# A change to a kernel

A Trainium2 kernel in raw Bass. Each change is traced through the code before it is run; then its result is given, and at the end why.

## The inputs

From the reference program:

~~~python
kernel_name = 'mk_vit_tower_d1_tok_img768_r4_5d4c5c'
~~~

The reference program's inputs, by name, type and shape:

~~~text
x: float32 [16, 3, 112, 112]
L0_tok_conv1_w: float32 [64, 3, 3, 3]
L0_tok_conv1_b: float32 [64]
L0_tok_gn1_g: float32 [64]
L0_tok_gn1_b: float32 [64]
L0_tok_rconv1_w: float32 [64, 64, 3, 3]
L0_tok_rconv1_b: float32 [64]
L0_tok_gn2_g: float32 [64]
L0_tok_gn2_b: float32 [64]
L0_tok_rconv2_w: float32 [64, 64, 3, 3]
L0_tok_rconv2_b: float32 [64]
L0_tok_proj_w: float32 [192, 64, 16, 16]
L0_tok_proj_b: float32 [192]
L0_tok_row_emb: float32 [256, 192]
L0_tok_col_emb: float32 [256, 192]
L0_attn_Wqkv: float32 [192, 576]
L0_attn_bqkv: float32 [576]
L0_attn_Wproj: float32 [192, 192]
L0_attn_bproj: float32 [192]
L0_ffn_gumbel_weights: float32 [3]
L0_ffn_n1l_g: float32 [192]
L0_ffn_n1l_b: float32 [192]
L0_ffn_n1s_g: float32 [192]
L0_ffn_n1s_b: float32 [192]
L0_ffn_w_qkv: float32 [192, 576]
L0_ffn_w_proj: float32 [192, 192]
L0_ffn_b_proj: float32 [192]
L0_ffn_n2l_g: float32 [192]
L0_ffn_n2l_b: float32 [192]
L0_ffn_n2s_g: float32 [192]
L0_ffn_n2s_b: float32 [192]
L0_ffn_w_fc1: float32 [192, 768]
L0_ffn_b_fc1: float32 [768]
L0_ffn_w_fc2: float32 [768, 192]
L0_ffn_b_fc2: float32 [192]
~~~

## The kernel

This version passes the check below. Parts that the changes do not touch are left out, as marked.

~~~python
# ... lines 1 to 6 stand in the diff
B, C, P, CH, E = 16, 3, 16, 64, 192
HP = 7
ROWS = B * HP
NPAT = ROWS * HP
SL, WD = 9, 18
PAD = SL * WD
HALF = 8 * P
U = 8
Q = 4
UNITS = NPAT // U
GU = 14
GROUPS = UNITS // GU
G = GU * U
FU = E // U
RUN = (U - 1) * PAD + 8 * WD + P
PLANE = (NPAT + 2 * U + 1) * PAD
KA, KC = 72, 108
WS = 64.0
# ... lines 25 to 35 stand in the diff
    def did(self, ins):
        ins.then_inc(self.sem, 1)
        self.at = self.at + 1
    def wait(self):
        self.eng.wait_ge(self.sem, self.at)
def build_front(nc, a, emb, xs, ts, wrd):
    scr = nc.dram_tensor("x_planes", (12, PLANE), F16)
    wlod = nc.dram_tensor("w_lo", (128, HALF * E), F16)
    with ExitStack() as ctx:
        def sb(name, shape, dt=F32):
            return ctx.enter_context(nc.sbuf_tensor("sb_" + name, shape, dt))
        def sem(name):
            return ctx.enter_context(nc.semaphore(name))
        WALL = (HALF + 2 * WCH) * E
        wall = sb("wall", [128, WALL], F16)
        whi = wall[:, 0:HALF * E].rearrange("p (n e) -> p n e", e=E)
        wlo = wall[:, HALF * E:WALL].rearrange("p (b n e) -> p b n e", b=2, e=E)
        arena = sb("arena", [128, 2, 2 * G * HALF], F16)
# ... lines 54 to 63 stand in the diff
        N1, N2 = (0, 1), (2, 3)
        wide = (Q, Q, U, U)
        bn6 = [sb(f"bn6_{s}", [128, w, 6]) for s, w in enumerate(wide)]
        ms = [sb(f"ms_{s}", [128, 2, w, 2]) for s, w in enumerate(wide)]
        msq = [sb(f"msq_{s}", [128, w, 2]) for s, w in enumerate(wide)]
        mst = [sb(f"mst_{s}", [128, 2, w]) for s, w in enumerate(wide)]
        tmp = [sb(f"tmp_{s}", [128, 5, w]) for s, w in enumerate(wide)]
        gsc = [sb(f"gsc_{s}", [128, w]) for s, w in enumerate(wide)]
        gsh = [sb(f"gsh_{s}", [128, w]) for s, w in enumerate(wide)]
        wid = sb("wid", [128, 2, 3, U])
# ... lines 74 to 80 stand in the diff
        tc_ = [b1f[:, i * COL:(i + 1) * COL].rearrange("p (t n) -> p t n", n=DENSE) for i in range(NTC)]
        tbias = b1f[:, NTC * COL:NTC * COL + 2 * DENSE].rearrange("p (e n) -> p e n", e=2)
        WR = C * P * P
        wr = [f32q[0:E // 2, 0:WR + 1], g2f[0:E // 2, :, :].rearrange("p a b -> p (a b)")[:, 0:WR + 1]]
        b0, b1 = arena[:, 0, :], arena[:, 1, :]
        n = 2 * C * 7 * 256
        xt = b0[0:ROWS, 0:n].bitcast(F32).rearrange("p (c w n) -> p c w n", c=C, w=7)
        xhl = b0[0:ROWS, n:n + 12 * 7 * PAD].rearrange("p (q n) -> p q n", q=12)
        n += 12 * 7 * PAD
        fws = b0[:, n:n + 1536].rearrange("p (h t m) -> p h t m", h=2, t=6)
        n += 1536
        tws = b0[:, n:n + 2 * TR].rearrange("p (h m) -> p h m", h=2)
        n += 2 * TR
        w1hl = b0[0:KC, n:n + 256].rearrange("p (h m) -> p h m", h=2)
        n += 256
        zt = b0[0:12, n:n + U * PAD]
        wlst = b1[:, 0:HALF * E].rearrange("p (n e) -> p n e", n=HALF)
        stage = [f32q[:, :], b1[:, HALF * E:HALF * E + 2 * U * DENSE].bitcast(F32)]
# ... lines 99 to 106 stand in the diff
        xsd = xsm[:, 168:231].rearrange("p (k n) -> p k n", k=3)
        rc = [[ctx.enter_context(nc.psum_tensor(f"rc{i}{q}", [128, 512], F32)) for q in range(2)] for i in range(2)]
        c1 = [ctx.enter_context(nc.psum_tensor(f"c1_{q}", [128, 512], F32)) for q in range(2)]
        pj = ctx.enter_context(nc.psum_tensor("pj", [128, 512], F32))
        st = ctx.enter_context(nc.psum_tensor("st", [128, 512], F32))
        s_wld, s_xld, s_wprep, s_w1s = sem("weights_loaded"), sem("x_loaded"), sem("weights_prepared"), sem("w1_placed")
        s_cst, s_xvar, s_xstd, s_xz, s_xhl, s_xch = (sem("constants"), sem("x_var"), sem("x_std"), sem("x_zeroed"),
                                               sem("x_split"), sem("x_chain"))
        s_scr, s_zero, s_padz = sem("x_stored"), sem("zero_tile"), sem("pads_zeroed")
# ... lines 116 to 119 left out
        s_ts = [sem(f"t_stored{i}") for i in range(2)]
        s_wst = sem("w_lo_stored")
        s_wch = [sem(f"w_chunk{i}") for i in range(2)]
        s_im = [sem(f"im_loaded{i}") for i in range(2)]
        s_c1, s_rc = sem("conv1_done"), sem("rconv_done")
# ... lines 125 to 130 stand in the diff
        s_tc, s_tb = [sem(f"fold_colour{i}") for i in range(NTC)], sem("fold_bias")
        s_tcd, s_wz, s_wr = sem("colour_summed"), sem("wr_sums"), sem("wr_stored")
        block = ctx.enter_context(nc.Block())
        def over_groups(eng, group):
            group(0, 0, True)
            with eng.Fori(0, (GROUPS - 1) // 2) as i:
                group(2 * i + 1, 1, False)
                group(2 * i + 2, 0, False)
        def slot2(j, p, q, old):
            return (2 * GU + 2 * p + q - 3) * Q if old else j * U * 2 + (2 * p + q - 3) * Q
        def over_units(eng, g, pair, first):
            pair(g * GU, 0, first)
            with eng.Fori(1, GU // 2) as j:
                pair(g * GU + 2 * j, j, False)
# ... lines 145 to 151 stand in the diff
            sp.dma_start(grp[:, :], a["grp"]).then_inc(s_wld, 16)
            def load_proj(n, p):
                sp.dma_start(stage[p], a["proj"][:, bass.ds(n * (U * DENSE), U * DENSE)]).then_inc(s_pld[p], 16)
            load_proj(0, 0)
            load_proj(1, 1)
            sp.dma_start(xt, a["x"].rearrange("c p w n -> p c w n")).then_inc(s_xld, 16)
            sp.wait_ge(s_wprep, W_READY)
            sp.dma_start(w1s[0:KA, :], w1hl[0:KA, 0, :]).then_inc(s_w1s, 16)
            sp.dma_start(w1s[KA:KC, :], w1hl[KA:KC, 1, :]).then_inc(s_w1s, 16)
            def fold_io(i, p, last):
# ... lines 162 to 166 left out
                sp.dma_start(bass.AP(tensor=ts.tensor, offset=n * (U * TR * DENSE),
                                     ap=[[DENSE, TR], [TR * DENSE, U], [1, DENSE]]),
# ... lines 169 to 180 left out
            for n, k in ((NPAT, U), (NPAT + U, U), (NPAT + 2 * U, 1)):
                sp.dma_start(bass.AP(tensor=scr, offset=n * PAD, ap=[[PLANE, 12], [1, k * PAD]]),
                             zt[:, 0:k * PAD]).then_inc(s_scr, 16)
            def load_im(u, p):
                for kx in range(3):
                    sp.dma_start(im[p][24 * kx:24 * kx + 24, 0:RUN],
                                 bass.AP(tensor=scr, offset=u * (U * PAD) + kx,
                                         ap=[[PLANE, 12], [WD, 2], [1, RUN]])).then_inc(s_im[p], 16)
                    sp.dma_start(im[p][KA + 12 * kx:KA + 12 * kx + 12, 0:RUN],
                                 bass.AP(tensor=scr, offset=u * (U * PAD) + kx,
                                         ap=[[PLANE, 6], [WD, 2], [1, RUN]])).then_inc(s_im[p], 16)
# ... lines 192 to 194 left out
            sp.wait_ge(s_scr, 16 * 8)
            load_im(0, 0)
            load_im(1, 1)
            for p in range(2):
# ... lines 199 to 205 stand in the diff
                             wlod.ap()[:, CHS[c] * E:(CHS[c] + CHN[c]) * E]).then_inc(s_wch[c % 2], 16)
            def group(g, b, first):
                if not first:
                    sp.wait_ge(s_wst, 16)
                for j in range(GU // 2):
                    for p in range(2):
# ... lines 212 to 222 stand in the diff
                for half in range(2):
                    n = 27 * half + 9 * c
                    sp.dma_start(tc_[m % NTC][:, 9 * half:9 * half + 9, :].rearrange("p t n -> p (t n)"),
                                 ts[e * (E // 2):(e + 1) * (E // 2), n:n + 9, :].rearrange("e t n -> e (t n)")
# ... lines 227 to 229 left out
            load_chunk(GROUPS, 0)
            load_chunk(GROUPS, 1)
            for e in range(2):
                sp.dma_start(tbias[:, e, :], ts[e * (E // 2):(e + 1) * (E // 2), TR - 1, :]).then_inc(s_tb, 16)
            for m in range(4):
                load_colour(m)
            load_chunk(GROUPS, 2)
            load_colour(4)
            load_chunk(GROUPS, 3)
            sp.wait_ge(s_tcd, 1)
            load_colour(5)
            for c in range(4, NCH):
                load_chunk(GROUPS, c)
            sp.wait_ge(s_tcd, C)
# ... lines 244 to 251 stand in the diff
            gp = nc.gpsimd
            gp.memset(half_neg[:, :], -0.5).then_inc(s_cst, 1)
            gp.memset(half_pos[:, :], 0.5).then_inc(s_cst, 1)
            gp.memset(zeros[:, :], 0.0).then_inc(s_cst, 1)
# ... lines 256 to 260 left out
            def norm(stage_, s, n):
                w = wide[s]
                ch = Chain(pool, s_pch[stage_], n * 6)
                mean, sq, (t1, t2, t3, t4, t5) = mst[s][:, 0, :], mst[s][:, 1, :], (tmp[s][:, k, :] for k in range(5))
                bias, gam, bet = (wid[:, stage_, k, 0:w] for k in range(3))
                pool.wait_ge(s_rd[stage_], n + 2)
                ch.did(gp.tensor_tensor(t1, mean, mean, ALU.mult))
                ch.did(gp.tensor_tensor(t2, mean, bias, ALU.subtract))
                ch.wait()
                ch.did(gp.tensor_tensor(t3, sq, t1, ALU.subtract))
# ... lines 271 to 277 left out
                gp.tensor_tensor(gsh[s][:, :], bet, t4, ALU.subtract).then_inc(s_sh[stage_], 1)
# ... lines 279 to 285 left out
            pool.wait_ge(s_padz, 3)
# ... lines 287 to 291 left out
        def _(act):
            def fold_step(i, p, first):
                n = 2 * i + p
                for q in range(2):
                    act.wait_ge(s_fold, 2 * n + q + 1)
                    nc.scalar.activation(whi[:, :, bass.ds(n * U + q * Q, Q)].rearrange("p n e -> p e n"),
                                         rc[p][q][:, :].rearrange("p (e n) -> p e n", e=Q),
                                         ACT.Copy, scale=1.0 / WS).then_inc(s_whi, 1)
# ... lines 300 to 302 left out
                for k, bank in enumerate((c1[0], c1[1], pj)):
                    nc.scalar.activation(tev[p][:, :, 3 * P * k:3 * P * (k + 1)],
                                         bank[0:TR, 0:384].rearrange("p (e n) -> p e n", e=U),
                                         ACT.Copy, scale=1.0 / (WS * WS)).then_inc(s_tev, 1)
            act.wait_ge(s_wprep, W_READY)
# ... lines 308 to 312 left out
            def gelu1(k, q, guard=True):
                act.wait_ge(s_sh[0], k + 1)
                if guard:
                    act.wait_ge(s_sp1, k - 1)
                for m in range(Q):
                    ins = nc.scalar.activation(g1f[:, q * Q + m, :], c1[q][:, m * HALF:(m + 1) * HALF], ACT.Gelu,
                                               bias=gsh[q][:, m:m + 1], scale=gsc[q][:, m:m + 1])
                ins.then_inc(s_g1, 1)
            def gelu2_at(u, q, p):
# ... lines 322 to 324 left out
                for m in range(Q):
                    ins = nc.scalar.activation(g2f[:, q * Q + m, :], rc[p][q][:, m * HALF:(m + 1) * HALF], ACT.Gelu,
                                               bias=gsh[s][:, q * Q + m:q * Q + m + 1],
                                               scale=gsc[s][:, q * Q + m:q * Q + m + 1])
                ins.then_inc(s_g2, 1)
# ... lines 330 to 333 left out
            def group(g, b, first):
                def pair(u0, j, first, head):
                    for p in range(2):
                        u = u0 + p
                        for q in range(2):
# ... lines 339 to 341 left out
                            if head and 2 * p + q == 3:
                                act.wait_ge(s_pj, 1 if first else g)
# ... lines 344 to 350 left out
            act.sem_inc(s_g2, 4)
# ... lines 352 to 357 left out
            for k in range(2 * UNITS - 3, 2 * UNITS):
                gelu2_at(k // 2, k % 2, k // 2 % 2)
                hi2(k // 2, k % 2, 0, (2 * GU + k - 2 * UNITS) * Q)
        @block.tensor
        def _(pe):
            def bands(out, w, buf, q):
                v = buf[:, :, :].rearrange("p h (g r w) -> p h g r w", g=U, r=SL)
                n = 0
                for t in range(2):
                    for m in range(3):
                        for wp, xp in ((0, 0), (0, 1), (1, 0)):
                            last = nc.tensor.matmul(out, w[:, wp, 3 * t + m, :],
                                                    v[:, xp, q * Q:q * Q + Q, t:t + 8, m:m + P],
                                                    start=(n == 0), stop=(n == 17))
                            n += 1
                            yield last
            def run(gen, count=None):
                last = None
                for k, last in enumerate(gen):
# ... lines 377 to 382 stand in the diff
                for q in range(2):
                    if not first:
                        pe.wait_ge(s_wlo, 2 * (n - 2) + q + 1)
                    run(bands(rc[p][q][:, :], fws, ghl[p], q)).then_inc(s_fold, 1)
                if not (first and p == 0):
                    pe.wait_ge(s_tev, 3 * n)
                v = ghl[p][:, :, :].rearrange("p h (g r w) -> p h g r w", g=U, r=SL)
                for k, bank in enumerate((c1[0], c1[1], pj)):
                    for m, (wp, xp) in enumerate(((0, 0), (0, 1), (1, 0))):
                        last = nc.tensor.matmul(bank[0:TR, 0:384], tws[:, wp, :], v[:, xp, :, 3 * k:3 * k + 3, 1:17],
                                                start=(m == 0), stop=(m == 2))
                last.then_inc(s_tps, 1)
            pe.wait_ge(s_wprep, W_READY)
            for p in range(2):
                fold_step(0, p, True)
            with pe.Fori(1, FU // 2) as i:
                for p in range(2):
# ... lines 400 to 439 stand in the diff
                    for _ in range(count):
                        last = run(conv, 1)
                        done[0] += 1
# ... lines 443 to 469 stand in the diff
                    return group0(g, b, first)
# ... lines 471 to 481 stand in the diff
            conv1(0, 0)
            conv1(1, 0)
            means(0, 0, 0, 0)
            means(0, 1, 1, 0)
            pe.wait_ge(s_im[1], 96)
# ... lines 487 to 489 left out
            means(1, N2[1], UNITS - 1, 2 * UNITS + 2)
            for c in range(NCH):
                chunk_waits(GROUPS, c)
                last = run(project(0, CHS[c], CHS[c] + CHN[c]))
                last.then_inc(s_pj if c == NCH - 1 else s_pc, 1)
        @block.vector
# ... lines 496 to 507 stand in the diff
                v.scalar_tensor_tensor(lo, src, WS, hi, ALU.mult, ALU.subtract).then_inc(s_wprep, 1)
                n += 2
            assert n == W_READY
            def proj_split(i, p, first):
                n = 2 * i + p
                dve.wait_ge(s_pld[p], 16 * (i + 1))
                if not first:
                    dve.wait_ge(s_tps, n - 1)
                hi, lo = (ghl[p][:, h, :].rearrange("p (r w) -> p r w", w=WD)[:, :, 1:17] for h in range(2))
                src = stage[p].rearrange("p (r w) -> p r w", w=P)
                v.tensor_scalar(hi, src, WS, None, ALU.mult).then_inc(s_psp, 1)
                dve.wait_ge(s_psp, 2 * n + 1)
                v.scalar_tensor_tensor(lo, src, WS, hi, ALU.mult, ALU.subtract).then_inc(s_psp, 1)
            def w_lo(i, p):
                n = 2 * i + p
                for q in range(2):
                    dve.wait_ge(s_whi, 2 * n + q + 1)
                    sl = bass.ds(n * U + q * Q, Q)
                    v.scalar_tensor_tensor(wlst[:, :, sl].rearrange("p n e -> p e n"),
                                           rc[p][q][:, :].rearrange("p (e n) -> p e n", e=Q), 1.0 / WS,
                                           whi[:, :, sl].rearrange("p n e -> p e n"), ALU.mult,
                                           ALU.subtract).then_inc(s_wlo, 1)
            dve.wait_ge(s_padz, 2)
# ... lines 531 to 536 left out
            for k in range(21):
                ins = v.bn_aggr(xmv[:, k, :], x6[:, k, :])
            ins.then_inc(s_xhl, 1)
            dve.wait_ge(s_xhl, 1)
            v.tensor_scalar(xsd[:, 0, :], xmv[:, :, 1], 256.0 / 255.0, None, ALU.mult).then_inc(s_xvar, 1)
# ... lines 542 to 548 left out
            v.tensor_scalar(xsd[:, 2, :], xsd[:, 1, :], 1e-6, float(P) ** 0.5, ALU.add, ALU.mult).then_inc(s_xvar, 1)
# ... lines 550 to 552 left out
            for k in range(21):
                t = xt[:, k // 7, k % 7, :]
                v.tensor_scalar(t, t, xmv[:, k, 0:1], xsd[:, 0, k:k + 1], ALU.subtract, ALU.mult).then_inc(s_xch, 1)
# ... lines 556 to 558 left out
            for q in range(6):
                c, pr = q // 2, q % 2
                src = xt[:, c].rearrange("p w (r k j) -> p w r k j", k=2, j=P)[:, :, :, pr, :]
                dst = [xhl[:, 6 * h + q, :].rearrange("p (w r j) -> p w r j", w=7, r=SL)[:, :, 1:9, 1:17]
                       for h in range(2)]
                v.tensor_copy(dst[0], src).then_inc(s_xhl, 1)
                dve.wait_ge(s_xhl, 2 * q + 2)
                v.tensor_tensor(dst[1], src, dst[0], ALU.subtract).then_inc(s_xhl, 1)
# ... lines 567 to 570 left out
            one = zeros[:, :]
            dve.wait_ge(s_cst, 3)
            for s in range(2):
                v.tensor_scalar(wid[:, s, 0, :], one, 0.0, par[:, 3 * s:3 * s + 1], ALU.mult, ALU.add)
                for k in (1, 2):
                    v.tensor_scalar(wid[:, s, k, :], one, 0.0, par[:, 3 * s + k:3 * s + k + 1], ALU.mult, ALU.add)
            v.tensor_scalar(par[:, 0:1], par[:, 0:1], WS, None, ALU.mult).then_inc(s_wid, 1)
            v.tensor_scalar(par[:, 3:4], par[:, 3:4], WS, None, ALU.mult).then_inc(s_wid, 1)
            dve.wait_ge(s_wid, 2)
            for s in range(2):
                ins = v.tensor_scalar(wid[:, s, 0, :], one, 0.0, par[:, 3 * s:3 * s + 1], ALU.mult, ALU.add)
            ins.then_inc(s_padz, 1)
            dve.wait_ge(s_tps, FU)
            dve.wait_ge(s_padz, 3)
            dve.wait_ge(s_scr, 16 * 8)
            v.sem_inc(s_rd[0], 1)
# ... lines 587 to 592 stand in the diff
            def moments(stage_, s, n0):
                ch = Chain(dve, s_dch[stage_], n0)
                ch.wait()
                b6 = bn6[s][:, :, :].rearrange("p g (e k) -> p g e k", e=2)
                ch.did(v.tensor_scalar(ms[s][:, 0, :, :], b6[:, :, :, 1], par[:, 3 * stage_:3 * stage_ + 1], None, ALU.add))
                ch.did(v.tensor_scalar(ms[s][:, 1, :, :], b6[:, :, :, 2], 2.0 / HALF, EPS * WS * WS, ALU.mult, ALU.add))
                dve.wait_ge(s_dch[stage_], ch.at - 1)
                ch.did(v.tensor_tensor(msq[s][:, :, :], ms[s][:, 0, :, :], ms[s][:, 0, :, :], ALU.mult))
                ch.wait()
                v.tensor_tensor(ms[s][:, 1, :, :], ms[s][:, 1, :, :], msq[s][:, :, :], ALU.add).then_inc(s_ms[stage_], 1)
            def read_means(stage_, s, n):
# ... lines 604 to 623 stand in the diff
                hi, lo = (g2[:, buf, h, bass.ds(slot, Q), :] for h in range(2))
# ... lines 625 to 630 stand in the diff
                    channel_stats(0, N1[q], c1[q], 0)
                    moments(0, N1[q], 7 * (k + 2) + 4)
                    if n2:
                        dve.wait_ge(s_rc, k)
                        if q == 1:
                            channel_stats(1, N2[p], rc[p][0], 0)
# ... lines 637 to 643 stand in the diff
                        old = head and 2 * p + q < 3
                        split2(k - 3, 1 - q, 1 - b if old else b, slot2(j, p, q, old))
                    if q == 0 and n2:
                        read_means(1, N2[1 - p], u - 1)
                def pair(u0, j, first, head):
                    for p in range(2):
                        for q in range(2):
                            if head and p == 1 and q == 1:
                                dve.wait_ge(s_pj, g if not first else 1)
                            slot(u0 + p, q, p, j, head, first)
                pair(g * GU, 0, first, True)
                with dve.Fori(1, GU // 2) as j:
# ... lines 656 to 665 stand in the diff
            moments(0, 0, 4)
            dve.wait_ge(s_c1, 3)
            channel_stats(0, 1, c1[1], 0)
# ... lines 669 to 675 stand in the diff
                group(2 * i + 1, 1, False)
                tokens(2 * i)
                group(2 * i + 2, 0, False)
                tokens(2 * i + 1)
            K = 2 * UNITS
            dve.wait_ge(s_rc, K)
            channel_stats(1, N2[1], rc[1][1], Q)
            moments(1, N2[1], 11 * (UNITS - 1) + 8)
            read_means(1, N2[1], UNITS - 1)
            for k in (K - 3, K - 2, K - 1):
                split2(k, k % 2, 0, (2 * GU + k - K) * Q)
            dve.wait_ge(s_pj, GROUPS)
            dve.wait_ge(s_sp1, K + 1)
# ... lines 689 to 692 left out
            for c in range(C):
                for m in (2 * c, 2 * c + 1):
                    dve.wait_ge(s_tc[m % NTC], 32 * (m // NTC + 1))
                for ky in range(3):
                    for kx in range(3):
                        for py in range(2):
                            d = py - ky + 1
                            half, off = (0, (d + 1) // 2) if d % 2 else (1, d // 2)
                            lo, hi = max(0, kx - 1), min(P, P + kx - 1)
# ... lines 702 to 714 left out
                v.sem_inc(s_tcd, 1)
            tokens(GROUPS - 1)
NT = 8
TI = HP * HP
# ... lines 719 to 721 left out
HT = NH // 2
NTOK = NT * 128
LOWEST = float(np.finfo(np.float32).min)
def build_tail(nc, a, emb, xs, wrd, out):
    with ExitStack() as ctx:
        def sb(name, shape, dt=F32):
            return ctx.enter_context(nc.sbuf_tensor("tl_" + name, shape, dt))
        def sem(name):
            return ctx.enter_context(nc.semaphore("t_" + name))
# ... lines 731 to 776 left out
        bank = [ctx.enter_context(nc.psum_tensor(f"bank{i}", [128, 512], F32)) for i in range(8)]
# ... lines 778 to 783 left out
        AX = mybir.AxisListType
# ... lines 785 to 797 left out
        def _(sp):
            def ld(dst, src):
                sp.dma_start(dst, src).then_inc(done, 16)
            done = d_w
# ... lines 802 to 815 left out
            for dst, src in ((xst, xs), (embt, emb)):
                sp.dma_start(dst[64:64 + TI, NT - 1, :], src[NPAT - TI:NPAT, :]).then_inc(d_x[NT // 2 - 1], 16)
                sp.dma_start(dst[64 + TI:128, NT - 1, :], src[0:64 - TI, :]).then_inc(d_x[NT // 2 - 1], 16)
            done = d_wb
# ... lines 820 to 839 left out
        def _(pool):
# ... lines 841 to 849 left out
            def kblocks(at, t):
# ... lines 851 to 854 left out
                for i in range(2):
                    for k in range(2):
                        src = qkT[:, 2 + k, t * 128 + 64 * i:t * 128 + 64 * i + TI]
                        ins = nc.gpsimd.tensor_tensor(
                            kb[n % 2][:, i, k, :, :], src.unsqueeze(1).broadcast_to((HC, HT, TI)),
                            hmask[:, :].unsqueeze(2).broadcast_to((HC, HT, TI)), ALU.mult)
                ins.then_inc(kb_r, 1)
# ... lines 862 to 874 left out
        def _(act):
            act.wait_ge(d_w, 16 * NW)
            def copy(dst, src, done, **kw):
                nc.scalar.activation(dst, src, ACT.Identity if kw else ACT.Copy, **kw).then_inc(done, 1)
# ... lines 879 to 899 left out
            def attention(at):
# ... lines 901 to 906 left out
                for i in range(NT):
                    act.wait_ge(v_p, NT * at + i + 1)
                    src = bank[i % 4][:, 0:2 * E].rearrange("p (a j n) -> p a j n", a=2, j=HT)
# ... lines 910 to 1112 left out
        def _(dve):
            v = nc.vector
            count = [0]
            def link(ins):
                count[0] += 1
                ins.then_inc(dch, 1)
                dve.wait_ge(dch, count[0])
            def exchange(at):
                dve.wait_ge(ln_tc, 2 * NT * (at + 1))
                a4, b4 = (t[:, :, :].rearrange("p k (t i n) -> p (k t) i n", i=2, n=64) for t in (xTs, xT))
                for i in range(2):
                    ins = v.tensor_copy(a4[:, :, i, :], b4[:, :, 1 - i, :])
                ins.then_inc(xch, 1)
# ... lines 1126 to 1129 left out
            def normed(n, t, x, dst):
                dve.wait_ge(ln_r[n], t + 1)
                v.tensor_scalar(dst[:, t, :], x[:, t, :], mv[:, t, 0:1], rs[:, t:t + 1], ALU.subtract,
                                ALU.mult).then_inc(ln_x[n], 1)
# ... lines 1134 to 1144 left out
            for k in range(NT // 2):
                dve.wait_ge(d_x[k], 64 + 64 * (k == NT // 2 - 1))
                tiles = embt[:, 2 * k:2 * k + 2, :]
# ... lines 1148 to 1167 left out
            v.sem_inc(prp, 1)
            def attention(at, x):
                def soft(t):
# ... lines 1171 to 1175 left out
                    src = [bank[2 * (n % 2) + k][:, 0:HT * TI].rearrange("p (a b) -> p a b", a=HT) for k in range(2)]
                    heads = [slice(HT * k, HT * k + HT) for k in range(2)]
                    if at == 0:
                        for k in range(2):
                            ins = v.tensor_tensor(p[:, heads[k], 0:TI], src[k],
                                                  causal[:, :].unsqueeze(1).broadcast_to((128, HT, TI)), ALU.add)
                        link(ins)
                        src = [p[:, heads[k], 0:TI] for k in range(2)]
                    for k in range(2):
                        ins = v.tensor_reduce(m[:, heads[k]], src[k], AX.X, ALU.max)
                    link(ins)
                    for k in range(2):
                        ins = v.tensor_tensor(p[:, heads[k], 0:TI], src[k],
                                              m[:, heads[k]].unsqueeze(2).broadcast_to((128, HT, TI)), ALU.subtract)
                    ins.then_inc(sc_r, 1)
                soft(0)
                soft(1)
                for t in range(NT + 1):
# ... lines 1194 to 1201 left out
                    if t < NT:
                        dve.wait_ge(y_p, n + 1)
                        dve.wait_ge(dch, count[0])
                        v.tensor_tensor(y[:, :].rearrange("p (a b) -> p a b", a=NH),
                                        bank[6][:, 0:E].rearrange("p (a b) -> p a b", a=NH),
                                        ri[n % 2][:, :].unsqueeze(2).broadcast_to((128, NH, HS)), ALU.mult).then_inc(y_c, 1)
# ... lines 1208 to 1212 left out
            def norms(at, t):
# ... lines 1214 to 1222 left out
                else:
                    if t < NT:
                        variance(3, t, x2)
                    if 1 <= t <= NT:
                        normed(3, t - 1, x2, xn)
                        ins = v.tensor_tensor(h[:, t - 1, :], h[:, t - 1, :], x2[:, t - 1, :], ALU.add)
# ... lines 1229 to 1236 left out
            for half in range(2):
                for t in range(4):
                    dve.wait_ge(m_p, t + 1 if half == 0 else 12 + t + 1)
                    n = 4 * half + t
                    v.tensor_tensor(h[:, n, :], h[:, n, :], bank[4 + t][:, 0:E], ALU.add).then_inc(m_c, 1)
def build_program(nc, a, out):
    emb = nc.dram_tensor("scratch_emb", (NPAT, E), F32).ap()
    xs = nc.dram_tensor("scratch_x", (NPAT, C * P * P), F32).ap()
    ts = nc.dram_tensor("scratch_fold", (E, TR, SL * P), F32).ap()
    wrd = nc.dram_tensor("scratch_residual", (E, C * P * P + 1), F32).ap()
    build_front(nc, a, emb, xs, ts, wrd)
    build_tail(nc, a, emb, xs, wrd, out)
def layout(inp):
    o = {}
    tokp = {k[7:]: v for k, v in inp.items() if k.startswith("L0_tok_")}
    o["x"] = inp["x"].reshape(B, C, HP, P, HP, P).transpose(1, 0, 2, 4, 3, 5).reshape(C, ROWS, HP, P * P)
    names = ("conv1_b", "gn1_g", "gn1_b", "rconv1_b", "gn2_g", "gn2_b", "rconv2_b")
# ... lines 1254 to 1264 stand in the diff
        tb[half, :, 27 * half:27 * half + 27] = w1.reshape(CH, 27)
    o["tband"] = tb.reshape(128, TR)
    wb = np.zeros((KC, 2, CH), w1.dtype)
    for kx in range(3):
        for c in range(C):
            for dy in range(4):
                par, up = dy % 2, dy // 2
                rows = [kx * 24 + (6 * k + 2 * c + par) * 2 + up for k in range(2)] + [KA + kx * 12 + (2 * c + par) * 2 + up]
                for half in range(2):
                    if 0 <= dy - half <= 2:
                        wb[rows, half] = w1[:, c, dy - half, kx]
    o["w1band"] = wb.reshape(KC, 128)
    i = (np.arange(128) % CH) // 2
    o["grp"] = ((i[:, None] == i[None, :]) / 8.0).astype(np.float32)
    pw = np.zeros((2, CH, E, SL, P), tokp["proj_w"].dtype)
    w = tokp["proj_w"].transpose(1, 0, 2, 3)
    pw[0, :, :, 1:9], pw[1, :, :, 0:8] = w[:, :, 1::2], w[:, :, 0::2]
    o["proj"] = pw.reshape(128, E * DENSE)
    o["ident"] = np.eye(128, dtype=np.float32)
# ... lines 1284 to 1288 left out
    at = []
    for k in range(HP):
        low = int(np.float32(k) / np.float32(HP) * np.float32(vocab))
        high = int(np.float32(k + 1) / np.float32(HP) * np.float32(vocab))
# ... lines 1293 to 1327 left out
~~~

## The check

Each version is built for the chip and then run in the instruction-level simulator with its race detector on. The run must end, and the outputs must be finite and agree with the reference within bounds. A version can fail by a data race, a semaphore race, a deadlock, NaN or inf, wrong values, a read of memory that it has not written, or a refusal by the build. The simulator fills memory that was never written with NaN and refuses most reads of bytes that still belong to an earlier tile.

## Change 1, to the kernel above

~~~diff
--- before.py
+++ after.py
@@ -1,6 +1,7 @@
 import concourse.bass as bass
 from concourse import mybir
 from contextlib import ExitStack
+import itertools
 import numpy as np
 F32, F16 = mybir.dt.float32, mybir.dt.float16
 ALU, ACT = mybir.AluOpType, mybir.ActivationFunctionType
@@ -25,11 +26,13 @@
 EPS = 1e-5
 TR = 55
 DENSE = SL * P
-NCH = 6
-CHN = [22, 22, 21, 21, 21, 21]
+NCH = 12
+CHN = [11] * 8 + [10] * 4
 CHS = [sum(CHN[:c]) for c in range(NCH)]
-WCH = max(CHN)
-W_READY = 9
+WCH = 12
+W_READY = 10
+HB = U * PAD + WD
+MID = 48
 class Chain:
     def __init__(self, eng, sem, base):
         self.eng, self.sem, self.at = eng, sem, base
@@ -54,10 +57,13 @@
         g2 = arena[:, :, :].rearrange("p b (h g n) -> p b h g n", h=2, g=G)
         f32q = sb("f32q", [128, U * DENSE])
         g1f = f32q[:, 0:U * HALF].rearrange("p (g n) -> p g n", g=U)
-        ghl = [sb(f"ghl_{i}", [128, 2, U * PAD], F16) for i in range(2)]
+        acts = [sb(f"acts_{i}", [128, 3, HB], F16) for i in range(2)]
+        ghl = [t[:, 0:2, 0:U * PAD] for t in acts]
+        hst = [sb(f"hst_{i}", [128, Q * PAD], F16) for i in range(2)]
         g2f = sb("g2f", [128, U, HALF])
         im = [sb(f"im_{i}", [KC, U * PAD], F16) for i in range(2)]
-        rws = sb("rws", [128, 2, 6, 128], F16)
+        rwd = sb("rwd", [128, 9, CH], F16)
+        rwl = sb("rwl", [128, 12, CH], F16)
         w1s = sb("w1s", [KC, 128], F16)
         grp = sb("grp", [128, 128])
         par = sb("par", [128, 7])
@@ -74,7 +80,7 @@
         zeros = sb("zeros", [128, U])
         half_neg = sb("half_neg", [128, U])
         half_pos = sb("half_pos", [128, 21])
-        tok = sb("tok", [G, E])
+        tok = sb("tok", [128, E])
         COL = TR // C * DENSE
         b1f = arena[0:E // 2, 1, :].bitcast(F32)
         NTC = 5
@@ -99,8 +105,8 @@
         wv = wlo[0:TR, :, :, :].rearrange("p a b c -> p (a b c)").bitcast(F32)
         tev = [wv[:, i * U * DENSE:(i + 1) * U * DENSE].rearrange("p (e n) -> p e n", e=U) for i in range(2)]
         wst = whi[:, 0:24, :].rearrange("p a c -> p (a c)").bitcast(F32)
-        rst32, fst32 = wst[:, 0:768], wst[:, 768:1536]
-        tst32, w1st32 = wst[:, 1536:1536 + TR], wst[0:KC, 1600:1728]
+        dst32, lst32, fst32 = wst[:, 0:576], wst[:, 576:1344], wst[:, 1344:2112]
+        tst32, w1st32 = wst[:, 2112:2112 + TR], wst[0:KC, 2176:2304]
         xsm = g2f[0:ROWS, :, :].rearrange("p a b -> p (a b)")
         x6 = xsm[:, 0:126].rearrange("p (k n) -> p k n", n=6)
         xmv = xsm[:, 126:168].rearrange("p (k n) -> p k n", n=2)
@@ -125,6 +131,8 @@
         s_ms, s_st, s_rd = ([sem(f"{n}{s}") for s in (1, 2)] for n in ("moments", "group_means", "means_read"))
         s_dch, s_pch, s_sh = ([sem(f"{n}{s}") for s in (1, 2)] for n in ("dve_chain", "pool_chain", "affine"))
         s_g1, s_sp1h, s_sp1 = sem("gelu1_done"), sem("split1_hi"), sem("split1_done")
+        s_rowz = sem("first_rows_zeroed")
+        s_dup = [[sem(f"hi_doubled{p}{q}") for q in range(2)] for p in range(2)]
         s_g2, s_sp2h, s_sp2 = sem("gelu2_done"), sem("split2_hi"), sem("split2_done")
         s_pc, s_pj, s_pjr, s_emb = sem("chunk_used"), sem("projected"), sem("tokens_out"), sem("emb_stored")
         s_tkh = sem("tokens_high_part")
@@ -145,7 +153,8 @@
         @block.sync
         def _(sp):
             sp.dma_start(par[:, :], a["params"]).then_inc(s_wld, 16)
-            sp.dma_start(rst32, a["rbands"]).then_inc(s_wld, 16)
+            sp.dma_start(dst32, a["rdup"]).then_inc(s_wld, 16)
+            sp.dma_start(lst32, a["rlow"]).then_inc(s_wld, 16)
             sp.dma_start(fst32, a["fbands"]).then_inc(s_wld, 16)
             sp.dma_start(tst32, a["tband"]).then_inc(s_wld, 16)
             sp.dma_start(w1st32, a["w1band"]).then_inc(s_wld, 16)
@@ -199,7 +208,15 @@
                 fold_io(FU // 2 - 1, p, True)
             sp.wait_ge(s_wlo, 2 * FU)
             sp.dma_start(wlod.ap(), b1[:, 0:HALF * E]).then_inc(s_wst, 16)
-            sp.sem_inc(s_emb, 16)
+            sp.sem_inc(s_emb, 32)
+            def double(k, p, q):
+                sp.wait_ge(s_sp1h, k + 1)
+                for row, half in ((0, 0), (0, 1), (1, 1), (1, 0)):
+                    sp.dma_start(acts[p][64 * half:64 * half + 64, row, q * Q * PAD + WD:(q + 1) * Q * PAD],
+                                 hst[q][64 * row:64 * row + 64, WD:Q * PAD]).then_inc(s_dup[p][q], 16)
+            def store_tokens(lo):
+                sp.dma_start(emb[bass.ds(lo, 64), :], tok[0:64, :]).then_inc(s_emb, 16)
+                sp.dma_start(emb[bass.ds(lo + 64, G - 64), :], tok[128 - (G - 64):128, :]).then_inc(s_emb, 16)
             def load_chunk(g, c):
                 sp.wait_ge(s_pc, (g - 1) * NCH + c + 1)
                 sp.dma_start(wlo[:, c % 2, 0:CHN[c], :].rearrange("p n e -> p (n e)"),
@@ -212,11 +229,14 @@
                         u = g * GU + 2 * j + p
                         sp.wait_ge(s_c1, 2 * u + 3)
                         load_im(u + 2, p)
-                    if not first and j < NCH:
-                        load_chunk(g, j)
+                        double(2 * u + 1, p, 1)
+                        double(2 * u + 2, 1 - p, 0)
+                        if not first and 2 * j + p < NCH:
+                            load_chunk(g, 2 * j + p)
                 if not first:
                     sp.wait_ge(s_pjr, g + 1)
-                    sp.dma_start(emb[bass.ds((g - 1) * G, G), :], tok[:, :]).then_inc(s_emb, 16)
+                    store_tokens((g - 1) * G)
+            double(0, 0, 0)
             over_groups(sp, group)
             def load_colour(m):
                 c, e = m // 2, m % 2
@@ -244,8 +264,9 @@
             for e in range(2):
                 sp.dma_start(wrd[e * (E // 2):(e + 1) * (E // 2), :], wr[e]).then_inc(s_wr, 16)
             sp.wait_ge(s_pjr, GROUPS + 1)
-            sp.dma_start(emb[(GROUPS - 1) * G:NPAT, :], tok[:, :]).then_inc(s_emb, 16)
-            sp.wait_ge(s_emb, 16 * GROUPS + 16)
+            store_tokens((GROUPS - 1) * G)
+            sp.wait_ge(s_emb, 32 * GROUPS + 32)
+            sp.wait_ge(s_dup[0][0], 64 * (UNITS // 2 + 1))
             sp.wait_ge(s_wr, 32)
         @block.gpsimd
         def _(pool):
@@ -377,6 +398,18 @@
                     if count is not None and k + 1 == count:
                         break
                 return last
+            def pairs(out, buf, q):
+                def rows(k, slot, m):
+                    return bass.AP(tensor=buf, offset=k * HB + (q * Q * SL + slot) * WD + m,
+                                   ap=[[3 * HB, 128], [PAD, Q], [WD, 8], [1, P]])
+                low = ((rwl[:, 3 * 2 + m, :], rows(2, 1, m), rwl[:, m, :], rows(2, 1, m)) for m in range(3))
+                edge = ((rwl[:, 3 * 3 + m, :], rows(2, 2, m), rwl[:, 3 + m, :], rows(2, 0, m)) for m in range(3))
+                odd, even = ((1, 1), (0, 1), (1, 2)), ((0, 0), (1, 1), (0, 1))
+                high = ((rwd[:, 3 * ky + m, :], rows(*odd[ky], m), rwd[:, 3 * ky + m, :], rows(*even[ky], m))
+                        for ky in (1, 2, 0) for m in range(3))
+                for n, (w_odd, x_odd, w_even, x_even) in enumerate(itertools.chain(low, edge, high)):
+                    nc.tensor.matmul(out[0:CH, :], w_odd, x_odd, start=(n == 0), stop=(n == 14))
+                    yield nc.tensor.matmul(out[CH:128, :], w_even, x_even, start=(n == 0), stop=(n == 14))
             def fold_step(i, p, first):
                 n = 2 * i + p
                 pe.wait_ge(s_psp, 2 * n + 2)
@@ -400,40 +433,49 @@
                     fold_step(i, p, False)
             def conv1(q, p):
                 v = im[p][:, :].rearrange("p (g r w) -> p g r w", g=U, r=SL)
-                nc.tensor.matmul(c1[q][:, :], w1s[:, :], v[:, q * Q:q * Q + Q, 0:8, 0:P], start=True, stop=True)
-                nc.tensor.matmul(c1[q][0:CH, :].rearrange("p (g n) -> p g n", g=Q)[:, :, 0:P], w1s[:, 0:CH],
-                                 v[:, q * Q:q * Q + Q, 8, 0:P], start=True, stop=True).then_inc(s_c1, 1)
+                nc.tensor.matmul(c1[q][0:CH, :], w1s[:, 0:CH], v[:, q * Q:q * Q + Q, 1:9, 0:P], start=True, stop=True)
+                nc.tensor.matmul(c1[q][CH:128, :], w1s[:, CH:128], v[:, q * Q:q * Q + Q, 0:8, 0:P],
+                                 start=True, stop=True).then_inc(s_c1, 1)
             def means(stage_, s, n, other):
                 pe.wait_ge(s_ms[stage_], n + 1)
                 pe.wait_ge(s_rd[stage_], n + 1)
                 pe.wait_ge(s_rd[1 - stage_], other + 1)
-                nc.tensor.matmul(st[:, 0:4 * wide[s]], grp[:, :], ms[s][:, :, :, :].rearrange("p a b k -> p (a b k)"),
-                                 start=True, stop=True).then_inc(s_st[stage_], 1)
+                for h in range(2):
+                    last = nc.tensor.matmul(st[64 * h:64 * h + 64, 0:4 * wide[s]], grp[:, 64 * h:64 * h + 64],
+                                            ms[s][:, :, :, :].rearrange("p a b k -> p (a b k)"), start=True, stop=True)
+                last.then_inc(s_st[stage_], 1)
             def project(b, n0, n1):
                 for n in range(n0, n1):
                     c = max(k for k in range(NCH) if CHS[k] <= n)
                     to_low = (HALF + (c % 2) * WCH + n - CHS[c] - n) * E
                     both = bass.AP(tensor=wall, offset=n * E, ap=[[WALL, 128], [to_low, 2], [1, E]])
-                    yield nc.tensor.matmul(pj[0:G, 0:2 * E], g2[:, b, 0, :, n], both, start=(n == 0), stop=False)
-                    yield nc.tensor.matmul(pj[0:G, 0:E], g2[:, b, 1, :, n], whi[:, n, :], start=False, stop=(n == HALF - 1))
+                    tiles = ((0, 0), (64, MID))
+                    for at, k in tiles:
+                        last = nc.tensor.matmul(pj[at:at + 64, 0:2 * E], g2[:, b, 0, k:k + 64, n], both,
+                                                start=(n == 0), stop=False)
+                    yield last
+                    for at, k in tiles:
+                        last = nc.tensor.matmul(pj[at:at + 64, 0:E], g2[:, b, 1, k:k + 64, n], whi[:, n, :],
+                                                start=False, stop=(n == HALF - 1))
+                    yield last
             def chunk_waits(g, c):
                 if c == 0:
                     pe.wait_ge(s_sp2, 2 * GU * g + 2)
                     pe.wait_ge(s_pjr, g)
                 pe.wait_ge(s_wch[c % 2], 16 * ((NCH // 2) * (g - 1) + c // 2 + 1))
-            def emit(u, q, p, g, b, first, im_count, s_idx=None):
+            def emit(u, q, p, g, b, first, pairs_done, s_idx=None):
                 k2 = not (first and p == 0)
                 pe.wait_ge(s_sp1, 2 * u + q + 1)
                 pe.wait_ge(s_g2, 2 * u + q + 1)
-                conv = bands(rc[p][q][:, :], rws, ghl[p], q)
+                conv = pairs(rc[p][q], acts[p], q)
                 proj, c, part = iter(()), 0, 0
                 if s_idx is not None and s_idx >= 4:
-                    c, part = divmod(s_idx - 4, 4)
+                    c, part = divmod(s_idx - 4, 2)
                     if part == 0:
                         chunk_waits(g, c)
-                    lo, hi = (CHS[c] + (CHN[c] * (part + x)) // 4 for x in range(2))
+                    lo, hi = (CHS[c] + (CHN[c] * (part + x)) // 2 for x in range(2))
                     proj = project(1 - b, lo, hi)
-                share = (2 * (hi - lo)) / 18 if s_idx is not None and s_idx >= 4 else 0
+                share = (2 * (hi - lo)) / 15 if s_idx is not None and s_idx >= 4 else 0
                 done = [0, 0]
                 def woven(count):
                     last = None
@@ -443,27 +485,29 @@
                         while done[1] < int(done[0] * share + 0.5):
                             done[1] += 1
                             done_proj = run(proj, 1)
-                            if done[1] == 2 * (hi - lo) and part == 3:
+                            if done[1] == 2 * (hi - lo) and part == 1:
                                 done_proj.then_inc(s_pj if c == NCH - 1 else s_pc, 1)
                                 if c == NCH - 1:
                                     pe.sem_inc(s_pc, 1)
                     return last
-                woven(8)
+                woven(6)
+                pe.wait_ge(s_dup[p][q], 64 * (pairs_done + 1))
+                woven(1)
                 means(0, N1[q], 2 * u + q + 2, u - (q == 0) if k2 else 0)
-                woven(4)
+                woven(3)
                 if q == 1:
-                    pe.wait_ge(s_im[p], im_count)
+                    pe.wait_ge(s_im[p], 96 * (pairs_done + 2))
                 pe.wait_ge(s_g1, 2 * u + q + 2)
                 conv1(1 - q, 1 - p if q == 0 else p)
                 woven(3)
                 if q == 0 and k2:
                     means(1, N2[1 - p], u - 1, 2 * u + q + 3)
-                woven(3).then_inc(s_rc, 1)
+                woven(2).then_inc(s_rc, 1)
             def group0(g, b, first):
                 def pair(u0, j, first):
                     for p in range(2):
                         for q in range(2):
-                            emit(u0 + p, q, p, 0, 0, first, 96 * (j + 2))
+                            emit(u0 + p, q, p, 0, 0, first, j)
                 over_units(pe, 0, pair, True)
             def group(g, b, first):
                 if first:
@@ -471,11 +515,12 @@
                 for j in range(GU // 2):
                     for p in range(2):
                         for q in range(2):
-                            emit(g * GU + 2 * j + p, q, p, g, b, False, 96 * (g * (GU // 2) + j + 2), 4 * j + 2 * p + q)
+                            emit(g * GU + 2 * j + p, q, p, g, b, False, g * (GU // 2) + j, 4 * j + 2 * p + q)
             pe.sem_inc(s_c1, 1)
             pe.sem_inc(s_pc, 2)
             pe.sem_inc(s_pj, 1)
             pe.wait_ge(s_w1s, 32)
+            pe.wait_ge(s_rowz, 4)
             pe.wait_ge(s_im[0], 96)
             pe.wait_ge(s_tev, 3 * FU)
             pe.wait_ge(s_wlo, 2 * FU)
@@ -496,12 +541,18 @@
         def _(dve):
             v = nc.vector
             for p in range(2):
-                v.memset(ghl[p][:, :, :].rearrange("p a b -> p (a b)").bitcast(F32), 0.0).then_inc(s_padz, 1)
-            dve.wait_ge(s_wld, 16 * 6)
+                v.memset(hst[p][:, :].bitcast(F32), 0.0)
+                v.memset(acts[p][:, :, :].rearrange("p a b -> p (a b)").bitcast(F32), 0.0).then_inc(s_padz, 1)
+            dve.wait_ge(s_wld, 16 * 7)
             v.tensor_tensor(tst32[:, TR - 1:TR], par[:, 0:1], par[:, 6:7], ALU.add).then_inc(s_wprep, 1)
             dve.wait_ge(s_wprep, 1)
-            n = 1
-            for src, dst in ((rst32, rws), (fst32, fws), (tst32, tws), (w1st32, w1hl)):
+            dup, low = (t[:, :, :].rearrange("p a b -> p (a b)") for t in (rwd, rwl))
+            v.tensor_scalar(dup, dst32, WS, None, ALU.mult).then_inc(s_wprep, 1)
+            v.tensor_scalar(low, lst32, WS, None, ALU.mult).then_inc(s_wprep, 1)
+            dve.wait_ge(s_wprep, 2)
+            v.scalar_tensor_tensor(dup[CH:128], dst32[CH:128], WS, dup[CH:128], ALU.mult, ALU.subtract).then_inc(s_wprep, 1)
+            n = 4
+            for src, dst in ((fst32, fws), (tst32, tws), (w1st32, w1hl)):
                 hi, lo = (dst[:, k].rearrange("p a b -> p (a b)") if len(dst.shape) == 4 else dst[:, k, :] for k in range(2))
                 v.tensor_scalar(hi, src, WS, None, ALU.mult).then_inc(s_wprep, 1)
                 dve.wait_ge(s_wprep, n + 1)
@@ -587,6 +638,9 @@
             v.sem_inc(s_rd[1], 1)
             v.sem_inc(s_pjr, 1)
             v.sem_inc(s_sp2, 2)
+            for t in acts:
+                for q in range(2):
+                    v.memset(t[:, 0:2, q * Q * PAD:q * Q * PAD + WD], 0.0).then_inc(s_rowz, 1)
             def channel_stats(stage_, s, src, at):
                 for m in range(Q):
                     v.bn_stats(bn6[s][:, at + m, :], src[:, m * HALF:(m + 1) * HALF]).then_inc(s_dch[stage_], 1)
@@ -604,20 +658,16 @@
                 dve.wait_ge(s_st[stage_], n + 1)
                 v.tensor_reduce(mst[s][:, :, :], st[:, 0:4 * wide[s]].rearrange("p (a b k) -> p a b k", a=2, k=2),
                                 mybir.AxisListType.X, ALU.add).then_inc(s_rd[stage_], 1)
-            def split1(k, q, p):
+            def split1(k, q, p, doubled):
                 dve.wait_ge(s_g1, k + 1)
+                if doubled is not None:
+                    dve.wait_ge(s_dup[1 - p][q], 64 * doubled)
                 src = g1f[:, q * Q:q * Q + Q, :].rearrange("p g (r w) -> p g r w", w=P)
-                hi, lo = (ghl[p][:, h, :].rearrange("p (g r w) -> p g r w", g=U, r=SL)[:, q * Q:q * Q + Q, :, 1:17]
-                          for h in range(2))
-                parts = ((slice(0, 128), slice(1, 8), slice(1, 8)), (slice(0, 64), slice(8, 9), slice(0, 1)),
-                         (slice(64, 128), slice(0, 1), slice(0, 1)))
-                for half, to, at in parts:
-                    ins = v.tensor_copy(hi[half, :, to, :], src[half, :, at, :])
-                ins.then_inc(s_sp1h, 1)
+                hi = hst[q][:, :].rearrange("p (g r w) -> p g r w", g=Q, r=SL)[:, :, 1:9, 1:17]
+                lo = acts[p][:, 2, q * Q * PAD:(q + 1) * Q * PAD].rearrange("p (g r w) -> p g r w", g=Q, r=SL)[:, :, 1:9, 1:17]
+                v.tensor_copy(hi, src).then_inc(s_sp1h, 1)
                 dve.wait_ge(s_sp1h, k + 1)
-                for half, to, at in parts:
-                    ins = v.tensor_tensor(lo[half, :, to, :], src[half, :, at, :], hi[half, :, to, :], ALU.subtract)
-                ins.then_inc(s_sp1, 1)
+                v.tensor_tensor(lo, src, hi, ALU.subtract).then_inc(s_sp1, 1)
             def split2(k, q, buf, slot):
                 dve.wait_ge(s_sp2h, k + 1)
                 src = g2f[:, q * Q:q * Q + Q, :]
@@ -625,6 +675,7 @@
                 v.tensor_tensor(lo, src, hi, ALU.subtract).then_inc(s_sp2, 1)
             def group(g, b, first):
                 def slot(u, q, p, j, head, first):
+                    pair_at = g * (GU // 2) + j
                     k = 2 * u + q
                     n2 = not (first and p == 0 and q == 0)
                     dve.wait_ge(s_c1, k + 4)
@@ -637,7 +688,10 @@
                         else:
                             channel_stats(1, N2[1 - p], rc[1 - p][1], Q)
                     read_means(0, N1[q], k + 2)
-                    split1(k + 1, 1 - q, p if q == 0 else 1 - p)
+                    if q == 0:
+                        split1(k + 1, 1, p, (pair_at + p) if n2 else None)
+                    else:
+                        split1(k + 1, 0, 1 - p, pair_at + 1)
                     if q == 0 and n2:
                         moments(1, N2[1 - p], 11 * (u - 1) + 8)
                     if not (first and p == 0) and not (first and p == 1 and q == 0):
@@ -656,10 +710,10 @@
                     pair(g * GU + 2 * j, j, False, False)
             def tokens(g):
                 dve.wait_ge(s_pj, g + 2)
-                dve.wait_ge(s_emb, 16 * g + 16)
-                v.tensor_scalar(tok[:, :], pj[0:G, 0:E], 1.0 / WS, None, ALU.mult).then_inc(s_tkh, 1)
+                dve.wait_ge(s_emb, 32 * g + 32)
+                v.tensor_scalar(tok[:, :], pj[:, 0:E], 1.0 / WS, None, ALU.mult).then_inc(s_tkh, 1)
                 dve.wait_ge(s_tkh, g + 1)
-                v.scalar_tensor_tensor(tok[:, :], pj[0:G, E:2 * E], 1.0 / WS, tok[:, :], ALU.mult,
+                v.scalar_tensor_tensor(tok[:, :], pj[:, E:2 * E], 1.0 / WS, tok[:, :], ALU.mult,
                                        ALU.add).then_inc(s_pjr, 1)
             dve.wait_ge(s_c1, 2)
             channel_stats(0, 0, c1[0], 0)
@@ -669,7 +723,7 @@
             moments(0, 1, 11)
             read_means(0, 0, 0)
             read_means(0, 1, 1)
-            split1(0, 0, 0)
+            split1(0, 0, 0, None)
             group(0, 0, True)
             dve.wait_ge(s_wst, 16)
             with dve.Fori(0, (GROUPS - 1) // 2) as i:
@@ -1254,11 +1308,15 @@
     o["params"] = np.stack([np.concatenate([tokp[n], tokp[n]]) for n in names], 1)
     r1 = tokp["rconv1_w"].transpose(1, 2, 3, 0)
     r2 = tokp["rconv2_w"].transpose(0, 2, 3, 1)
-    rb, fb = np.zeros((2, CH, 2, 3, 2, CH), r1.dtype), np.zeros((2, CH, 2, 3, 2, CH), r1.dtype)
+    fb = np.zeros((2, CH, 2, 3, 2, CH), r1.dtype)
     for slot, hin, hout, ky in ((0, 0, 1, 0), (0, 1, 0, 0), (0, 1, 1, 1), (1, 0, 0, 1), (1, 0, 1, 2), (1, 1, 0, 2)):
-        rb[hin, :, slot, :, hout] = r1[:, ky]
         fb[hin, :, slot, :, hout] = r2[:, 2 - ky, ::-1]
-    o["rbands"], o["fbands"] = rb.reshape(128, 768), fb.reshape(128, 768)
+    o["fbands"] = fb.reshape(128, 768)
+    o["rdup"] = np.concatenate([r1, r1]).reshape(128, 9 * CH)
+    low = np.zeros((2, CH, 4, 3, CH), r1.dtype)
+    for kind, half, ky in ((0, 0, 2), (0, 1, 1), (1, 0, 0), (2, 0, 1), (2, 1, 0), (3, 1, 2)):
+        low[half, :, kind] = r1[:, ky]
+    o["rlow"] = low.reshape(128, 12 * CH)
     w1 = tokp["conv1_w"]
     tb = np.zeros((2, CH, TR), w1.dtype)
     for half in range(2):
~~~

### Trace

1. The diff in order.
   - Constants: NCH=12, CHN sums to 88+40=128, WCH=12, W_READY=10, HB=1314, MID=48.
   - Buffers: `acts` [128,3,1314] with `ghl` a view of it, `hst`, `rwd`, `rwl`, `tok` [128,E]; staging slices in `wst`.
   - Semaphores: `s_rowz`, `s_dup[p][q]`.
   - SP: two weight loads, `double`, `store_tokens`, s_emb in steps of 32, chunk loads per unit, end waits.
   - PE: `pairs`, `conv1` halves, `means` halves, `project` in two column tiles, `emit` with 15 steps.
   - DVE: memsets, weight preparation, row zeroing, `split1`, `tokens`.
   - Host: `rdup`, `rlow`.

2. Space and views. Bytes per partition: wall falls from (128+44)·384 to (128+24)·384, −7680. acts minus ghl is 15768−10368=+5400, hst +2592, weights 2688−3072=−384. The net is −72, so space closes. `wst` holds 24·192/2=2304 floats; 576+768+768=2112, 2112+55=2167, 2176+128=2304. It fits exactly. `wv` holds 2·12·192/2=2304 floats and `tev` needs 2·8·144=2304. This also fits exactly.

3. Weight preparation counts. Seven loads precede `dve.wait_ge(s_wld, 16 * 7)`: par, rdup, rlow, fbands, tband, w1band, grp. s_wprep goes 1 (tst), 2 (dup), 3 (low); the wait at 2 is for dup; the in-place low part makes 4; the loop starts at n=4 and adds 6, giving 10, which the assert accepts. `dup[CH:128]` and `dst32[CH:128]` both start at partition 64, so the two SBUF inputs share a quadrant, the condition the Trainium skill's VectorE page sets.

4. Does the new convolution compute the same thing? `pw[0]` takes rows `1::2` into slots 1:9 and `pw[1]` rows `0::2` into 0:8, so half 0 is odd rows, half 1 even. `conv1` now reads im rows 1:9 for half 0 and 0:8 for half 1: position r is row 2r+1 or 2r. `split1` puts both at slots 1..8. Plane 0 slot s is then row 2s−1 and plane 1 slot s is row 2s−2.
   Odd output 2r+1 needs rows 2r, 2r+1, 2r+2: (1,1), (0,1), (1,2), as `odd` says. Even output 2r needs 2r−1, 2r, 2r+1: (0,0), (1,1), (0,1), as `even` says.
   Low plane: even uses kind 0 at slot 1 (half 0 ky 2, half 1 ky 1) and kind 1 at slot 0 (half 0 ky 0). Odd uses kind 2 at slot 1 (ky 1, ky 0) and kind 3 at slot 2 (half 1 ky 2). All agree with `rlow`. `rwd` holds high weights below partition 64 and low ones above, and each high plane is duplicated, so products hi·hi, lo·hi, hi·lo are all present. 3+3+9=15 matches stop at n=14.

5. Padding and bounds. The largest read is q=1, slot 2, m=2: (36+2)·18+2+3·162+7·18+15=1313, inside 1314. Could the fold leave nonzero pads? It fills columns 1:17 of every slot in planes 0 and 1. `double` rewrites everything from +WD to the half's end, zero columns included, from memset `hst`; the row at each half's start is zeroed by the four `s_rowz` memsets, after `dve.wait_ge(s_tps, FU)`, and PE waits for 4. The tail row and plane 2 pads keep the first memset. The q=0 read of slot 9 touches q=1's first row, which neither the DMA nor the lo write touches. Closed.

6. Can a doubling DMA overwrite a plane still being read? s_c1 is index+2 after conv1 of that index: `dve.wait_ge(s_c1, 2)` is taken before index 0's statistics. Slot k waits k+4, index k+2, which emit k−1 issues. `split1(k+1)` reuses what emit k−3 read. By the TensorE page matmuls complete in program order, so emit k−3 finished before that conv1 increment. The DMA follows through `s_sp1h`. Closed for both `lo` and the DMA.

7. Does `hst` get rewritten under its DMA? For q=0, u=2·pair_at+p, the wait is `s_dup[1-p][1]` at pair_at+p rounds: p=1 needs unit u−1's round pair_at+1, p=0 needs pair_at. For q=1 the wait is `s_dup[p][0]` at pair_at+1, unit u itself. First trip has None, with nothing before it. u=97: 64·49. Each matches. The full 64 means all four DMAs landed. Can a later round fill the count early? Round n+1 on one semaphore starts after the split for k+4, after PE passed its wait for k. The DMA page's warning on shared semaphores therefore does not bite.

8. PE waits `64 * (pairs_done + 1)`; unit 2·pairs_done+p is round pairs_done+1. `96 * (pairs_done + 2)` equals the old counts. The extra split for unit 98 goes to `s_dup[0][0]`; SP waits 64·50 at the end, covering 49+1 rounds.

9. Is there a cycle through SP? Iteration u: load_im(u+2) needs index 2u+1; double(2u+1) needs slot 2u; double(2u+2) needs slot 2u+1, which needs emit 2u, which needs double(2u) from the prior iteration. `load_chunk(g, c)` at local unit c needs chunk c−2, finished at s_idx 4+2(c−2)+1=2c+1. That emit needs double(2u+1) and load_im(u+2), both issued earlier in that same iteration, plus gelu index 2u+2, from slot 2u. No cycle. c=11: emits 26 and 27 use it, within 28. At group end s_pjr g+1 needs the last emit, whose double is already issued. For the tail, `s_pj` GROUPS is met by group 6's last emit, so that wait does not depend on the final projection.

10. Woven counts: 6+1+3+3+2=15. Chunk parts of 11 are 5 and 6 pairs; the rounded share gives 10 and 12 at the fifteenth step, so the s_pc increment is emitted.

11. Projection and tokens. Tiles at PSUM 0 and 64 hold tokens 0..63 and 48..111. Each has its own quadrants, so each start clears only its own bits, and the PSUM page allows different column tiles in one bank. `tok[80:128]` is tokens 64..111, matching `emb[lo+64]`. tokens(g) waits 32g+32, with 32 initial. `means` and `conv1` write both halves and increment on the last. `pj[:, ...]` has all 128 rows written.

12. No fault was found. The riskiest access is the doubling DMA into `acts` from `hst`; it is closed by the s_c1 wait before `split1`, by the `s_dup` wait inside it and by PE's `s_dup` wait. What remains open is lines left out, such as an unseen s_wld wait. The forecast is a pass.

Verdict before the run: it passes the check (chance of passing: 85 in 100).

### Result

The version passed the check. It also gave the right result on a Trainium2 chip.

## Why change 1 passed

A near version failed with a data race:

~~~text
RaceCondition: Single-core race (core 0)
WRITE(sb_acts_0) without proper synchronization with prior op READ(sb_acts_0) which is PE instruction #1111, but this WRITE is only synchronized with PE instructions through #1106. The current op is SDMA packets on HWDGE queue of SP (qSPDynamicHW) engines 0,1,2,3,4,5,6,7,8,9,10,11,12,13,14,15 (#91 on engine 0).
Prior Instruction I-3808 :  PE Matmult out=[dt.float32@rc00_set:[[512, 64], [1, 512]]] in=[dt.float16@sb_acts_0_set+1350:[[3942, 128], [162, 4], [18, 8], [1, 16]], dt.float16@sb_rwd_set+384:[[576, 128], [1, 64]]] start_tensor_calc=False stop_tensor_calc=False tile_size=(128, 64) tile_position=(0, 0) 
[cut]
~~~

From that version to this one:

~~~diff
--- before.py
+++ after.py
@@ -132,4 +132,5 @@
         s_dch, s_pch, s_sh = ([sem(f"{n}{s}") for s in (1, 2)] for n in ("dve_chain", "pool_chain", "affine"))
         s_g1, s_sp1h, s_sp1 = sem("gelu1_done"), sem("split1_hi"), sem("split1_done")
+        s_rowz = sem("first_rows_zeroed")
         s_dup = [[sem(f"hi_doubled{p}{q}") for q in range(2)] for p in range(2)]
         s_g2, s_sp2h, s_sp2 = sem("gelu2_done"), sem("split2_hi"), sem("split2_done")
@@ -212,6 +213,6 @@
                 sp.wait_ge(s_sp1h, k + 1)
                 for row, half in ((0, 0), (0, 1), (1, 1), (1, 0)):
-                    sp.dma_start(acts[p][64 * half:64 * half + 64, row, q * Q * PAD:(q + 1) * Q * PAD],
-                                 hst[q][64 * row:64 * row + 64, :]).then_inc(s_dup[p][q], 16)
+                    sp.dma_start(acts[p][64 * half:64 * half + 64, row, q * Q * PAD + WD:(q + 1) * Q * PAD],
+                                 hst[q][64 * row:64 * row + 64, WD:Q * PAD]).then_inc(s_dup[p][q], 16)
             def store_tokens(lo):
                 sp.dma_start(emb[bass.ds(lo, 64), :], tok[0:64, :]).then_inc(s_emb, 16)
@@ -520,4 +521,5 @@
             pe.sem_inc(s_pj, 1)
             pe.wait_ge(s_w1s, 32)
+            pe.wait_ge(s_rowz, 4)
             pe.wait_ge(s_im[0], 96)
             pe.wait_ge(s_tev, 3 * FU)
@@ -637,4 +639,7 @@
             v.sem_inc(s_pjr, 1)
             v.sem_inc(s_sp2, 2)
+            for t in acts:
+                for q in range(2):
+                    v.memset(t[:, 0:2, q * Q * PAD:q * Q * PAD + WD], 0.0).then_inc(s_rowz, 1)
             def channel_stats(stage_, s, src, at):
                 for m in range(Q):
~~~

The easiest place to break is the row shared by the two halves of a plane. In `pairs`, a q=0 read at slot 2 covers slots 2+27+7=36 at most, and slot 36 is the first row of q=1's half.

`double(2u+1)` fills that half once the high copy of `split1(2u+1)` is done. Slot 2u issues that split after the `s_c1` wait for k+4, which emit 2u−1 supplies, and after `read_means(0, N1[q], k + 2)`, whose `s_st` count comes from the `means` that emit 2u issues after seven of its fifteen steps. The plane 1 reads of slot 36 (ky=2) come later in that emit, and nothing holds the DMA back until they are done.

This version starts the copy at `q * Q * PAD + WD`, with source `hst[q][..., WD:Q * PAD]`, so slot 36 is never rewritten. The fold had left data there, so four `v.memset(t[:, 0:2, ...])` clear the first rows once, and PE holds at `pe.wait_ge(s_rowz, 4)`.

The near version copied the whole half. Its message shows a q=0 matmul into `rc00` reading offset 1350 = 1314+36, which is plane 1, slot 2, m=0, with weights at 384 = 6·64 (ky=2). An SP-queue DMA wrote `sb_acts_0` synchronised only through PE #1106, while the read is #1111. The message does not print the DMA's range, but the rest singles out the q=1 copy. With no projection woven in, the fifth matmul before this read is the second `means` matmul of the same emit, the one that releases `split1(2u+1)`. The repaired q=0 copy still overlaps this read in slots 2 to 35, so an unordered q=0 copy would still race.

The message supplies the rule: a write needs ordering after a prior read of the same bytes. The code shows the overlap.

The trace in hindsight. The forecast was right. Step 5 decided it: "The q=0 read of slot 9 touches q=1's first row, which neither the DMA nor the lo write touches". It also cites the `s_rowz` memsets and the PE wait. 

Steps 6 and 12 are incomplete. Both credit the `s_c1` wait, which orders emit k−3 before the rewrite, and step 12 adds the `s_dup` waits, which order the reuse of `hst` and PE's reads after the copy. None of them orders emit k's read of slot 36 before the copy. Only the `+WD` offset covers that pair.

Recounted and correct: −72 bytes, 15 steps, 64·50, read limit 1313, and tokens at `tok[80:128]`. The doubt in step 12 over left-out lines is settled for this build by the pass. The separate chip run gave the right result.

To carry over. When a DMA refills one half of a buffer while matmuls read the other, compute the last row each window reads across the boundary, and check that the refill skips that row or waits for that reader. If the row is skipped, check that something else initialises it before the first read.
